# A change to a kernel

A Trainium2 kernel in raw Bass. Each change is traced through the code before it is run; then its result is given, and at the end why.

## The inputs

The reference program's inputs, by name, type and shape:

~~~text
x: float32 [6250, 128]
src: int32 [200000]
dst: int32 [200000]
edge_type_32: int32 [200000]
edge_weight: float32 [200000]
edge_weight1: float32 [200000, 1]
L0_gnn_W1: float32 [128, 256]
L0_gnn_b1: float32 [128]
L0_gnn_W2: float32 [128, 256]
L0_gnn_b2: float32 [128]
L1_gnn_weight: float32 [8, 128, 128]
L1_gnn_w_comp: float32 [32, 8]
L1_gnn_bias_param: float32 [128]
~~~

## The kernel

This version passes the check below. Parts that the changes do not touch are left out, as marked.

~~~python
import numpy as np
import concourse.bass as bass
from concourse import mybir
from contextlib import ExitStack
P = 128
N, E, D = 6250, 200000, 128
RELS, BASES = 32, 8
NBLK = -(-N // P)
NPAD = NBLK * P
NFULL = N // P
NREST = N - NFULL * P
HI = NPAD // P
TBLK = 13
TILES = 1568
# ... lines 15 to 23 left out
BATCH = 16
RING1 = 32
BY_ACT = 8
BY_POOL = 5
ON_DVE = BATCH - BY_POOL
# ... lines 29 to 31 left out
STEP_TILES = 13
UNIT_TILES = 7
PARTS_OF_STEP = [(0, UNIT_TILES), (UNIT_TILES, STEP_TILES)]
# ... lines 35 to 37 left out
REGION = 346
CLASSES = 7
CLASS_BLOCKS = NBLK // CLASSES
CLASS_TILES = 52
PER = 4
ROUNDS_SORTED = CLASS_TILES // PER
GROUPS = CLASSES * ROUNDS_SORTED
# ... lines 45 to 48 left out
STEPS = (TILES - REGION) // STEP_TILES
# ... lines 50 to 54 left out
F32, I32, F16, BF16 = mybir.dt.float32, mybir.dt.int32, mybir.dt.float16, mybir.dt.bfloat16
# ... lines 56 to 59 left out
CHUNKS = []
for first, sizes, bank0 in PASSES:
    at = first
# ... lines 63 to 68 left out
CHUNK_OF = [c for c, (at, nb, bank) in enumerate(CHUNKS) for j in range(nb)]
COLS_MAX = 13 * P
OUT_BLOCKS = 4
OUT_CHUNKS = [(at, min(OUT_BLOCKS, NBLK - at)) for at in range(0, NBLK, OUT_BLOCKS)]
BLOCK_TILES = E // N
LATEST = 20
EARLIEST = LATEST + 2 * STEP_TILES - 2
NODES_SORTED = REGION * P * N // E
FIRST_G = (NODES_SORTED - 64) // P
LAST_S = (NODES_SORTED + 64) // P
# ... lines 79 to 84 stand in the diff
    return i % CLASSES * ROUNDS_SORTED + i // CLASSES
def ended_in(b):
    if b == NBLK - 1:
        return STEPS - 1
# ... lines 89 to 98 left out
    step, ring, b = EVENTS[n]
    return "kept" if in_both(b) and ring == "gathered" else "joined" if in_both(b) else "rectified"
def reused(n):
    step, ring, b = EVENTS[n]
    return b + RING_BLOCKS <= (NBLK - 1 if ring == "gathered" else LAST_S)
def wraps(n):
    step, ring, b = EVENTS[n]
# ... lines 106 to 108 left out
def events_to(step, what):
    return len([n for n, event in enumerate(EVENTS) if event[0] <= step and what(n)])
CHUNK_DONE = [max(EVENTS[n][0] for n in range(len(EVENTS)) if EVENTS[n][2] // OUT_BLOCKS == c) + 1 for c in range(len(OUT_CHUNKS))]
OUT_ORDER = sorted(range(len(OUT_CHUNKS)), key=lambda c: (CHUNK_DONE[c], c))
OUT_AT = []
for c in OUT_ORDER:
    OUT_AT.append(max(CHUNK_DONE[c], OUT_AT[-1] + 3 if OUT_AT and CHUNK_DONE[c] < STEPS - 2 else CHUNK_DONE[c]))
BLOCK_ORDER = [n for n in range(len(EVENTS)) if consumed(n) != "kept"]
def rectified_through(c):
# ... lines 118 to 127 stand in the diff
    return 2 * k + min(k, TYPED)
def scatter_after(t):
    return FIRST_SCATTER + t * 8 // 11
def rows_until(half):
# ... lines 132 to 137 stand in the diff
    return STEP_TILES * step + PARTS_OF_STEP[i][1] + wraps_to(step - 1, "gathered")
def added_wide(step, i):
    return PER * min(step, GROUPS) + i + 1 + wraps_to(step - 1, "sorted")
# ... lines 141 to 154 left out
def regular(nc, flag, x, src, dst, etype, w, w1, lin1, b1, lin2, b2, Wrel, wcomp, brel, out):
    with ExitStack() as ctx:
        def sb(name, shape, dt=F32):
            return ctx.enter_context(nc.sbuf_tensor(name, shape, dt))
        def sem(name):
            return nc.alloc_semaphore(name=name)
        A_d = nc.dram_tensor("adjacency", [NWIN, M1, P], F32).ap()
        A_rows = A_d.rearrange("w (d h) c -> (w d) (h c)", d=WIN)
        dst_d = nc.dram_tensor("dst_float", [E], F32).ap()
# ... lines 164 to 169 stand in the diff
        rec = sb("rec", [P, 4, TILES])
# ... lines 171 to 174 left out
        ident_h = sb("ident_h", [P, P], F16)
# ... lines 176 to 185 left out
        rel_of = sb("rel_of", [P, 2])
# ... lines 187 to 197 left out
        def cut(at, n):
            return arena[:, at:at + n]
# ... lines 200 to 233 left out
        XS = X[:].rearrange("p k c -> p (k c)").bitcast(BF16).rearrange("p (k h c) -> p k h c", h=2, c=D)
        LOW = cut(13696, NBLK * D // 2).bitcast(BF16).rearrange("p (k c) -> p k c", c=D)
# ... lines 236 to 243 left out
        ST2 = [h1_flat[:, j * HALF_ST2:(j + 1) * HALF_ST2].bitcast(BF16).rearrange("p (k e) -> p k e", e=PER * P) for j in range(2)]
        GT = [unused[:, j * 512:(j + 1) * 512] for j in range(2)]
        G2 = [cut(17280 + j * PER * D, PER * D).rearrange("p (t c) -> p t c", c=D) for j in range(2)]
        HR2 = [h1_flat[:, 3584 + j * 512:4096 + j * 512] for j in range(2)]
# ... lines 248 to 255 stand in the diff
        RANK = h1_flat[:, 1664:1664 + CLASSES * REGION].rearrange("p (k t) -> p k t", t=REGION)
# ... lines 257 to 264 left out
        SORTED = cut(19840, PER * P * 4)[0:GROUPS, :]
        SORTED_of = SORTED.rearrange("p (c e a) -> p c e a", c=PER, a=4)
        NODE = cut(21888, NBLK)
# ... lines 268 to 274 stand in the diff
        LOCN = cut(12928, PER * P)[0:GROUPS, :].rearrange("p (c e) -> p c e", c=PER)
        PS = ctx.enter_context(nc.psum_tensor("PS", [P, 8 * 512], F32))
        def bank(b, n=512, off=0):
            return PS[:, b * 512 + off:b * 512 + off + n]
# ... lines 279 to 333 left out
        s_hT = sem("nodes_multiplied_T")
        s_h1 = sem("hidden_made")
        s_h1T = sem("hidden_T_made")
        s_relu = sem("hidden_rectified")
        s_sq = sem("squares_summed")
        s_nrm = sem("norm_rooted")
        s_y = sem("residual_added")
# ... lines 341 to 349 left out
        s_low = sem("x1_low_parts_made")
# ... lines 351 to 359 stand in the diff
        s_u = sem("basis_sums_made")
# ... lines 361 to 364 left out
        s_freed = sem("ring_blocks_zeroed")
# ... lines 366 to 382 left out
        s_locn = sem("wide_places_made")
# ... lines 384 to 391 stand in the diff
        s_c2 = sem("wide_matrix_made")
        block = ctx.enter_context(nc.Block())
        N_SMALL = 16 * 10
        def tiles_of(t, first, parts, n):
# ... lines 396 to 423 left out
        def _(sp):
# ... lines 425 to 452 left out
            for k in range(4):
                sp.dma_start(wcd[k * RELS:(k + 1) * RELS, k, :], wcomp).then_inc(s_small, 16)
# ... lines 455 to 468 left out
            for l in range(2):
                for p, (at, sizes, bank0) in enumerate(PASSES):
                    width = sum(sizes) * P
                    for k in range(NBLK):
                        n = (l * 4 + p) * NBLK + k
                        if n >= 4:
# ... lines 475 to 485 stand in the diff
                    n = len([q for q in range(4) if t + 4 * q < STEP_TILES and tile + 4 * q < WHOLE])
# ... lines 487 to 492 stand in the diff
                if at + nb <= NFULL:
                    sp.dma_start(rows(out, at, nb), HY2[m % 2][:, 0:nb * P].rearrange("p (b c) -> p b c", c=D)).then_inc(s_out[m % 2], 16)
# ... lines 495 to 501 stand in the diff
                sp.dma_start(rows(x1_d, at, nb), in_blocks(made_in(c), nb)).then_inc(s_x1, 16)
            def residual_loaded(m):
                at, nb = OUT_CHUNKS[OUT_ORDER[m]]
                if m == 0:
                    for j in range(2):
                        sp.wait_ge(s_x1p[j], 16 * (KEPT_CHUNK // 2))
                    sp.wait_ge(s_x1, 16 * (len(CHUNKS) - KEPT_CHUNK))
# ... lines 509 to 512 left out
            for s in range(2, STEPS):
                while OUT_AT[kept] + 6 <= s:
                    stored(kept)
                    kept += 1
# ... lines 517 to 522 stand in the diff
                    residual_loaded(j)
                loaded = max(loaded, min(m + 2, len(OUT_ORDER)))
# ... lines 525 to 528 left out
        def _(pool):
# ... lines 530 to 537 left out
            nc.gpsimd.iota(iota[:], [[1, P]], base=0, channel_multiplier=0, allow_small_or_imprecise_dtypes=True).then_inc(s_iota, 1)
            nc.gpsimd.iota(vwin[:, 0, :], [[P * WIN, WBLK]], base=0, channel_multiplier=WIN, allow_small_or_imprecise_dtypes=True).then_inc(s_iota, 1)
# ... lines 540 to 630 left out
        def _(act):
# ... lines 632 to 691 left out
            for a, t in enumerate((SRC, LOC, ET, NORM)):
# ... lines 693 to 697 left out
                nc.scalar.activation(R4[:, :, a], t[:, 0:REGION], ACT.Copy).then_inc(s_r4, 1)
# ... lines 699 to 701 left out
            for h in PARTS:
                n = min(P, REGION - h * P)
                nc.scalar.activation(TOTALS[0:n, :, h], bank(7, CLASSES, 256 + h * CLASSES)[0:n, :], ACT.Copy).then_inc(s_totc, 1)
            for c, (at, nb, b) in enumerate(CHUNKS):
                n = nb * P
                act.wait_ge(s_hT, c + 1)
                nc.scalar.activation(XT[:, cols(at, nb)], bank(7, n), ACT.Relu, bias=bcol[:, 0:1]).then_inc(s_h1T, 1)
# ... lines 709 to 711 left out
                nc.scalar.activation(H1[:, at:at + nb, :].rearrange("p a b -> p (a b)"), bank(b, n), ACT.Copy).then_inc(s_h1, 1)
# ... lines 713 to 719 stand in the diff
                act.wait_ge(s_hT, len(CHUNKS) + c + 1)
# ... lines 721 to 735 left out
            def applied(c):
                at, nb, b = CHUNKS[c]
                h = c % 2
                act.wait_ge(s_shift, c - KEPT_CHUNK + 1)
# ... lines 740 to 743 left out
            def halved(c):
                at, nb, b = CHUNKS[c]
                act.wait_ge(s_ln, c + 1)
                nc.scalar.activation(XS[:, at:at + nb, 0, :], in_blocks(made_in(c), nb), ACT.Copy).then_inc(s_high, 1)
                act.wait_ge(s_left, c + 1)
                nc.scalar.activation(XS[:, at:at + nb, 1, :], in_blocks(left_in(c), nb), ACT.Copy).then_inc(s_mid, 1)
            for p in range(4):
# ... lines 751 to 764 left out
                for c in PASS_CHUNKS[p][-2:]:
                    if c < KEPT_CHUNK:
                        halved(c)
# ... lines 768 to 783 stand in the diff
                    act.wait_ge(s_u, UNIT[i - 2, "turn", 0] + 1)
                nc.scalar.activation(GT[i % 2], bank(2), ACT.Copy).then_inc(s_gc, 1)
            def turned_copied(i):
                n = UNIT[i, "turn", 0]
                act.wait_ge(s_u, n + 1)
                if i >= 2:
                    act.wait_ge(s_u, UNIT[i - 2, "wide", PER - 1] + 1)
                nc.scalar.activation(G2[i % 2].rearrange("p t c -> p (t c)"), bank(UNIT_BANKS[n % 4]), ACT.Copy).then_inc(s_turned, 1)
            def block_taken(n):
                step, ring, b = EVENTS[n]
                act.wait_ge(s_bp, n + 1)
                if consumed(n) == "kept":
                    nc.scalar.activation(kept_part(b), product_at(), ACT.Copy).then_inc(s_kept, 1)
                else:
                    c = b // OUT_BLOCKS
                    earlier = [o for o in range(len(OUT_CHUNKS)) if o < c and messages_of(o) is messages_of(c)]
                    if earlier:
                        act.wait_ge(s_ft, OUT_ORDER.index(earlier[-1]) + 1)
# ... lines 802 to 807 left out
                if reused(n):
# ... lines 809 to 811 left out
                    nc.scalar.activation(sums, zero[:, 0:1].unsqueeze(2).to_broadcast([P, BASES, width]), ACT.Copy).then_inc(s_freed, 1)
            def rooted(m):
                at, nb = OUT_CHUNKS[OUT_ORDER[m]]
                h = m % 2
# ... lines 816 to 842 stand in the diff
            pe.wait_ge(s_ident, 2)
# ... lines 844 to 906 left out
            def weight_sums(c):
# ... lines 908 to 910 left out
                pe.wait_ge(s_acc, (p + 1) * NBLK)
# ... lines 912 to 916 left out
            def linear(l, c):
# ... lines 918 to 921 left out
                if l:
# ... lines 923 to 929 stand in the diff
                        pe.wait_ge(s_relu, c)
                nc.tensor.matmul(bank(to, n), WT_sb[:, 2 * l, :], XT[:, cols(at, nb)], start=True, stop=False)
                nc.tensor.matmul(bank(to, n), WT_sb[:, 2 * l + 1, :], NT[c % 2][:, 0:n], start=False, stop=True).then_inc(s_hT, 1)
# ... lines 933 to 960 left out
            def sorted_transposed():
                pe.wait_ge(s_locn, 1)
                pe.wait_ge(s_sorted, 16)
                pe.wait_ge(s_y, PASS_CHUNKS[3][0])
# ... lines 965 to 971 stand in the diff
            for l in range(2):
                for p, (at, sizes, bank0) in enumerate(PASSES):
                    before = (l, p - 1) if p else (l - 1, 3)
                    for k in range(NBLK):
                        n = (l * 4 + p) * NBLK + k
                        pe.wait_ge(s_ld[n % 4], 16 * (n // 4 + 1))
                        if k == 0 and l * 4 + p >= 2:
# ... lines 979 to 981 left out
                            else:
                                pe.wait_ge(s_y, done - len(CHUNKS))
                        if l and p == 0:
                            pe.wait_ge(s_h1, CHUNK_OF[k] + 1)
# ... lines 986 to 1011 left out
            for c in final:
# ... lines 1013 to 1057 stand in the diff
                    if kind == "tile":
                        pe.wait_ge(s_addg, added_tiles(step, i))
                    elif kind == "wide":
# ... lines 1061 to 1063 left out
            def tiles_summed(s, i):
# ... lines 1065 to 1067 left out
                pe.wait_ge(s_c, half + 1)
                pe.wait_ge(s_gath[half % HELD_UNITS], 16 * rows_until(half))
                first, end = PARTS_OF_STEP[i]
# ... lines 1071 to 1074 left out
            def sources_turned(i):
                n = UNIT[i, "turn", 0]
                unit_bank_free(n)
                pe.wait_ge(s_gc, i + 1)
                for c in range(PER):
                    last = nc.tensor.transpose(bank(UNIT_BANKS[n % 4], P, c * P), GT[i % 2][:, c * P:(c + 1) * P], ident[:])
                last.then_inc(s_u, 1)
            def wide_summed(i, c):
                n = UNIT[i, "wide", c]
                unit_bank_free(n)
                pe.wait_ge(s_turned, i + 1)
                pe.wait_ge(s_c2, i + 1)
                nc.tensor.matmul(bank(UNIT_BANKS[n % 4], WIDE_BASIS), G2[i % 2][:, c, :], C2[i % 2][:, c, :, :].rearrange("p b j -> p (b j)"),
                                 start=True, stop=True).then_inc(s_u, 1)
            def block_multiplied(n):
# ... lines 1090 to 1096 left out
                    else:
                        pe.wait_ge(s_act, len([m for m in range(n) if consumed(m) != "kept"]))
# ... lines 1099 to 1144 stand in the diff
        @block.vector
        def _(dve):
# ... lines 1147 to 1229 left out
            def batch(n):
                if n >= 2:
                    dve.wait_ge(s_bmm, (n - 1) * BATCH // GROUP)
                first = n % 2 * BATCH
                part, whole, rest = slice(first, first + ON_DVE), slice(first, first + BATCH), slice(first + BY_ACT, first + ON_DVE)
# ... lines 1235 to 1302 left out
            def wide_places():
# ... lines 1304 to 1314 left out
                link(nc.vector.tensor_scalar(begun[:, 3:4], begun[:, 2:3], float(RING_NODES - WIDE), None, ALU.add))
# ... lines 1316 to 1321 stand in the diff
                junk = cut(13440, PER * P // 2).bitcast(BF16)[0:GROUPS, :]
                flat = LOCN.rearrange("p c e -> p (c e)")
                link(nc.vector.tensor_scalar(junk, flat, float(WIDE), None, ALU.is_ge, ALU.add, accum_out=bad[0:GROUPS, 7:8]))
                link(nc.vector.tensor_scalar(junk, flat, FAR - N, None, ALU.is_ge, ALU.add, accum_out=bad[0:GROUPS, 10:11]))
# ... lines 1326 to 1336 left out
                nc.vector.tensor_scalar(TABLE2, TABLE2, RING_NODES - 1, None, ALU.bitwise_and).then_inc(s_tab2, 1)
# ... lines 1338 to 1405 left out
            def spread(t, k, n):
                return t.unsqueeze(2).to_broadcast([P, k, n])
            def numbers(k, n):
                return iota[:, 0:n].unsqueeze(1).to_broadcast([P, k, n])
# ... lines 1410 to 1422 stand in the diff
            def matrix(s):
                if s:
                    dve.wait_ge(s_c, 2 * s)
# ... lines 1426 to 1433 stand in the diff
                    ks, n = slice(first, end), end - first
                    nc.vector.tensor_tensor(C[s % 2][:, ks, :, :], coef[:, ks, :].unsqueeze(3).to_broadcast([P, n, BASES, SPAN]),
                                            PLACE[:, ks, :].unsqueeze(2).to_broadcast([P, n, BASES, SPAN]), ALU.mult).then_inc(s_c, 1)
            def wide_matrix(i):
                q = group_of(i)
                if i:
                    dve.wait_ge(s_c2, i)
                link(nc.vector.tensor_tensor(PLACE2, numbers(PER, WIDE), spread(LOC2[:, q, :], PER, WIDE), ALU.is_equal))
# ... lines 1442 to 1452 stand in the diff
                    last = nc.vector.tensor_scalar(ST2[i % 2][:, k, :], SROW[i % 2], NODE[:, k:k + 1], None, ALU.is_equal)
                last.then_inc(s_st2, 1)
            def heads_loaded(values):
                return nc.values_load_multi_w_load_instructions(
                    values, engines=(mybir.EngineType.DVE,), min_val=0, max_val=RING_NODES - 1,
                    skip_runtime_bounds_check_because="the table holds numbers masked to the ring's size")[1]
            def tile_heads(s, i):
                first, end = PARTS_OF_STEP[i]
                return heads_loaded(table[0:1, REGION + s * STEP_TILES + first:REGION + s * STEP_TILES + end])
            def tile_added(s, i, j, base):
                n = UNIT[s, "tile", i]
                if j == 0:
                    dve.wait_ge(s_u, n + 1)
                count = added_tiles(s, i) - PARTS_OF_STEP[i][1] + PARTS_OF_STEP[i][0] + j
                if count:
                    dve.wait_ge(s_addg, count)
                a = SUMS_G[:, :, bass.ds(base, SPAN)]
                nc.vector.tensor_tensor(a, a, bank(UNIT_BANKS[n % 4], BASIS, j * BASIS).rearrange("p (b j) -> p b j", j=SPAN), ALU.add).then_inc(s_addg, 1)
            def wide_added(i, c, base):
                n = UNIT[i, "wide", c]
                dve.wait_ge(s_u, n + 1)
                count = added_wide(i, c) - 1
                if count:
# ... lines 1476 to 1491 stand in the diff
                if ring == "gathered":
                    dve.wait_ge(s_addg, added_after(step - 1, ring) + STEP_TILES + len(before))
# ... lines 1494 to 1502 left out
            def summed(m):
                at, nb = OUT_CHUNKS[OUT_ORDER[m]]
                n, h = nb * P, m % 2
                dve.wait_ge(s_ft, m + 1)
                dve.wait_ge(s_resid[h], 16 * (m // 2 + 1))
                nc.vector.tensor_tensor(HY2[h][:, 0:n], bank(3, n), HY2[h][:, 0:n], ALU.add).then_inc(s_y, 1)
                dve.wait_ge(s_y, len(CHUNKS) + m + 1)
                for j in range(nb):
                    link(nc.vector.bn_stats(bn[:, h, j, :], HY2[h][:, j * P:(j + 1) * P]))
                for j in range(nb):
                    link(nc.vector.bn_aggr(mv[:, h, j, :], bn[:, h, j, :]))
                dve.sem_inc(s_var, 1)
# ... lines 1515 to 1522 left out
                dve.sem_inc(s_ln, 1)
# ... lines 1524 to 1563 stand in the diff
    return not (isinstance(count, int) and count == 0)
# ... lines 1565 to 1582 left out
        self.wide = self.bins + 1
# ... lines 1584 to 1591 left out
SPARE = SORTS[1].tiles - E // P + 1
# ... lines 1593 to 1596 left out
def general(nc, flag, x, src, dst, etype, w, w1, lin1, b1, lin2, b2, Wrel, wcomp, brel, out):
    with ExitStack() as ctx:
        def sb(name, shape, dt=F32):
            return ctx.enter_context(nc.sbuf_tensor("general_" + name, shape, dt))
        def sem(name):
            return ctx.enter_context(nc.semaphore("general_" + name))
        rec_d = [nc.dram_tensor("general_by_source", [P * SORTS[0].tiles, 4], I32).ap(),
                 nc.dram_tensor("general_by_destination", [E + P * SPARE, 4], I32).ap()]
# ... lines 1605 to 1609 left out
        S = [sb(f"S{s}", [P, SORTS[s].tiles, 4], I32) for s in range(2)]
        Sf = [t[:].bitcast(F32) for t in S]
        X = sb("X", [P, NBLK, D])
# ... lines 1613 to 1619 left out
        ident_h = sb("ident_h", [P, P], F16)
# ... lines 1621 to 1679 left out
        def bank(b, n=512, off=0):
            return PS[:, b * 512 + off:b * 512 + off + n]
# ... lines 1682 to 1773 left out
                sp.dma_start(S[0][:, 0:RING, :], by_tile[:, 0:RING, :]).then_inc(srt[0]["first"], 16)
# ... lines 1775 to 1852 left out
        def _(act):
            with irregular(act):
# ... lines 1855 to 1946 left out
                def relations(i):
                    act.wait_ge(d["relT"], i + 1)
                    nc.scalar.activation(relT.rearrange("p a b -> p (a b)"), bank(0), ACT.Copy).then_inc(d["relTc"], 1)
# ... lines 1950 to 1984 left out
        def _(pe):
            with irregular(pe):
# ... lines 1987 to 2005 left out
                    nc.tensor.matmul(bank(s, cells), comp[:], oh[:, k, 0:cells], start=False, stop=True, skip_group_check=True).then_inc(d["summed"], 1)
# ... lines 2007 to 2102 left out
                def relations(i):
                    pe.wait_ge(d["rel"], i + 1)
                    for q in range(4):
                        last = nc.tensor.matmul(bank(0, P, q * P), rel[:, q * QUART:(q + 1) * QUART, :].rearrange("p a b -> p (a b)"), ident_h[:], start=True, stop=True)
                    last.then_inc(d["relT"], 1)
                def coefficients(i):
                    pe.wait_ge(d["relTc"], i + 1)
                    for q in range(4):
                        last = nc.tensor.matmul(bank(1, 32, q * 32), relT[:, q, :], wcd[:].rearrange("p a b -> p (a b)"), start=True, stop=True)
                    last.then_inc(d["coef"], 1)
# ... lines 2113 to 2150 left out
        def _(dve):
            with irregular(dve):
# ... lines 2153 to 2193 left out
                def starts(s):
                    st, d, L = SORTS[s], srt[s], SORTS[s].lanes
                    tiles, incl, ones_r, first = (tot[:, j, 0:st.bins] for j in range(4))
# ... lines 2197 to 2421 left out
                def spread(t, n):
                    return t.unsqueeze(2).to_broadcast([P, RING, n])
                def numbers(n):
                    return iota_f[:, 0:n].unsqueeze(1).to_broadcast([P, RING, n])
                def relations(i):
                    dve.wait_ge(d["rec"][0], i + (1 + R0[2]))
                    nc.vector.tensor_tensor(rel, numbers(RELS), spread(rringf[:, :, 3], RELS), ALU.is_equal).then_inc(d["rel"], 1)
                def coefficients(i):
                    if due(i * 4):
                        dve.wait_ge(d["cmat"], i * 4)
                    nc.vector.tensor_tensor(place, numbers(DWIN), spread(rringf[:, :, 1], DWIN), ALU.is_equal).then_inc(d["node"], 1)
                    dve.wait_ge(d["coef"], i + 1)
                    nc.vector.tensor_tensor(cn, bank(1, P).rearrange("p (t b) -> p t b", b=BASES),
                                            spread(rringf[:, :, 2], BASES), ALU.mult).then_inc(d["coefn"], 1)
# ... lines 2436 to 2492 left out
def kernel(**inputs):
# ... lines 2494 to 2497 left out
    for name in _INS:
# ... lines 2499 to 2502 left out
        args.append(nc.dram_tensor(f"in_{name}", a.shape, mybir.dt.from_np(a.dtype), kind="ExternalInput").ap())
    args.append(nc.dram_tensor("out_0", (N, D), F32, kind="ExternalOutput").ap())
    build(nc, *args)
    return run_bass_kernel_spmd(nc, [arrays], core_ids=[0]).results[0]["out_0"]
~~~

## The check

Each version is built for the chip and then run in the instruction-level simulator with its race detector on. The run must end, and the outputs must be finite and agree with the reference within bounds. A version can fail by a data race, a semaphore race, a deadlock, NaN or inf, wrong values, a read of memory that it has not written, or a refusal by the build. The simulator fills memory that was never written with NaN and refuses most reads of bytes that still belong to an earlier tile.

## Change 1, to the kernel above

~~~diff
--- before.py
+++ after.py
@@ -79,6 +79,7 @@
 AHEAD_S, EARLY_S = 112, 116
 UNIT_BANKS = [0, 1, 5, 6]
 KEPT_CHUNK = 10
+SOURCE_PARTS = [(0, 3), (3, 5), (5, CLASS_BLOCKS)]
 def sorted_begun(r):
     return max(AHEAD_S * r - EARLY_S, 0) // P
 def group_of(i):
@@ -118,10 +119,14 @@
     return len([n for n in BLOCK_ORDER if n <= max(m for m in BLOCK_ORDER if EVENTS[m][2] // OUT_BLOCKS == c)])
 UNITS = []
 for step in range(STEPS):
-    parts = [("tile", 0), ("tile", 1)]
+    if step == 0:
+        UNITS.append((0, "turn", 0))
+    UNITS.append((step, "tile", 0))
     if step < GROUPS:
-        parts = [("tile", 0), ("turn", 0), ("tile", 1)] + [("wide", i) for i in range(PER)]
-    UNITS += [(step, kind, i) for kind, i in parts]
+        UNITS += [(step, "wide", i) for i in range(PER)]
+    UNITS.append((step, "tile", 1))
+    if step + 1 < GROUPS:
+        UNITS.append((step + 1, "turn", 0))
 UNIT = {u: n for n, u in enumerate(UNITS)}
 TYPED = -(-REGION // P)
 def copies_to(k):
@@ -132,6 +137,8 @@
     return sum(PARTS_OF_STEP[n % 2][1] - PARTS_OF_STEP[n % 2][0] for n in range(half % HELD_UNITS, half + 1, HELD_UNITS))
 def groups_to(step):
     return min(step + 1, GROUPS)
+def marked_to(step):
+    return 2 * (step + 1) + groups_to(step)
 def wraps_to(step, ring):
     return events_to(step, lambda n: EVENTS[n][1] == ring and wraps(n))
 def added_tiles(step, i):
@@ -164,6 +171,8 @@
         rec_d = nc.dram_tensor("edge_records", [E, 3], F32).ap()
         rec2_d = nc.dram_tensor("sorted_records", [SLOTS + REGION * P, 4], F32).ap()
         x1_d = nc.dram_tensor("x1_table", [NPAD, D], F32).ap()
+        srow_d = nc.dram_tensor("sorted_source_rows", [GROUPS, PER * P], F16).ap()
+        srel_d = nc.dram_tensor("sorted_relations", [GROUPS, PER * P], F16).ap()
         X = sb("X", [P, NBLK, D])
         XT = sb("XT", [P, NPAD])
         H1 = sb("H1", [P, NBLK, D])
@@ -248,8 +257,9 @@
         HY2 = [h1_flat[:, 4608 + j * 512:5120 + j * 512] for j in range(2)]
         HR_SORTED, HR_MIXED = cut(20352, 512), cut(19840, 512)
         PLACE = XT[:, 5368:5368 + STEP_TILES * SPAN].rearrange("p (t j) -> p t j", j=SPAN)
-        REL2 = XT[:, 4240:4304].bitcast(F16).rearrange("p (t r) -> p t r", r=RELS)
-        RELT2 = XT[:, 4304:4432]
+        ETB2 = [XT[:, 5504 + j * 64:5568 + j * 64].bitcast(F16) for j in range(2)]
+        RELT2 = [XT[:, 5632 + j * P:5760 + j * P] for j in range(2)]
+        COEF = [XT[:, 5888 + j * 136:6024 + j * 136] for j in range(2)]
         SROW = [XT[:, 4432 + j * 256:4688 + j * 256].bitcast(F16) for j in range(2)]
         PLACE2 = XT[:, 4944:4944 + PER * WIDE].rearrange("p (t j) -> p t j", j=WIDE)
         KEPT = XT[:, 5112:5112 + (LAST_S - FIRST_G + 1) * P]
@@ -268,7 +278,8 @@
         EDGE_OF_CLASS = cut(21937, CLASSES + 1)
         PADS = cut(20700, 4 * PAD_RUN).rearrange("p (t a) -> p t a", a=4)
         SRCN = cut(21952, PER * P // 2).bitcast(F16)[0:GROUPS, :]
-        LOC2, ET2, NORM2 = (cut(22208 + j * GROUPS * PER, GROUPS * PER).rearrange("p (q c) -> p q c", c=PER) for j in range(3))
+        LOC2, NORM2 = (cut(22208 + j * GROUPS * PER, GROUPS * PER).rearrange("p (q c) -> p q c", c=PER) for j in range(2))
+        RELN = cut(22208 + 2 * GROUPS * PER, PER * P // 2).bitcast(F16)[0:GROUPS, :]
         TABLE2 = cut(16832, GROUPS * PER)[0:1, :].bitcast(I32)
         PARTS = range(TYPED)
         TOTALS = cut(23664, 14).bitcast(BF16)[:, 0:CLASSES * TYPED].rearrange("p (k h) -> p k h", h=TYPED)
@@ -351,9 +362,9 @@
         s_zero = sem("rings_zeroed")
         s_rel = sem("relations_marked")
         s_etb = [sem(f"types_spread{j}") for j in range(2)]
-        s_relT = sem("relations_transposed")
-        s_relc = sem("relations_copied")
+        s_etb2 = [sem(f"sorted_types_spread{j}") for j in range(2)]
         s_coef = sem("coefficients_multiplied")
+        s_coefc = sem("coefficients_copied")
         s_place = sem("places_scaled")
         s_c = sem("matrix_made")
         s_gath = [sem(f"nodes_gathered{j}") for j in range(HELD_UNITS)]
@@ -384,8 +395,9 @@
         s_sortt = sem("sorted_transposed")
         s_tab2 = sem("wide_heads_kept")
         s_sortcp = sem("sorted_copied")
-        s_srow = sem("source_rows_spread")
-        s_srowc = sem("source_rows_copied")
+        s_rown = sem("sorted_rows_made")
+        s_rowd = sem("sorted_rows_stored")
+        s_srow = [sem(f"source_rows_spread{j}") for j in range(2)]
         s_st2 = sem("sources_marked")
         s_gs = sem("sources_multiplied")
         s_gc = sem("sources_copied")
@@ -475,11 +487,20 @@
                             sp.wait_ge(s_dmm, n - 3)
                             sp.wait_ge(s_acc, min(n - 3, 4 * NBLK))
                         sp.dma_start(AB[n % 4][:, 0:width], A_rows[k * P:(k + 1) * P, at * P:at * P + width]).then_inc(s_ld[n % 4], 16)
+                        if n == 8 * NBLK - 6:
+                            sp.wait_ge(s_rown, 1)
+                            sp.dma_start(srow_d, SRCN).then_inc(s_rowd, 16)
+                            sp.dma_start(srel_d, RELN).then_inc(s_rowd, 16)
             def types_spread(s):
                 if s == 0:
-                    sp.wait_ge(s_sortcp, 3)
+                    sp.wait_ge(s_sortcp, 2)
+                    sp.wait_ge(s_rowd, 32)
                 if s >= 2:
-                    sp.wait_ge(s_rel, 2 * (s - 1))
+                    sp.wait_ge(s_rel, marked_to(s - 2))
+                if s < GROUPS:
+                    first = group_of(s) * PER * P
+                    for c in range(PER):
+                        sp.dma_start(ETB2[s % 2][c * RELS:(c + 1) * RELS, :], bass.AP(srel_d.tensor, first + c * P, [[0, RELS], [1, P]])).then_inc(s_etb2[s % 2], 16)
                 for t in range(4):
                     to = ETB[s % 2][t * RELS:(t + 1) * RELS, :].rearrange("r (q e) -> r q e", e=P)
                     tile = REGION + s * STEP_TILES + t
@@ -487,6 +508,10 @@
                     sp.dma_start(to[:, 0:n, :], bass.AP(etype.tensor, tile * P, [[0, RELS], [4 * P, n], [1, P]])).then_inc(s_etb[s % 2], 16)
                     if t + 4 * n < STEP_TILES and tile + 4 * n == WHOLE:
                         sp.dma_start(to[:, n, 0:HALF_TILE], bass.AP(etype.tensor, WHOLE * P, [[0, RELS], [1, HALF_TILE]])).then_inc(s_etb[s % 2], 16)
+            def source_rows_spread(i):
+                if i >= 2:
+                    sp.wait_ge(s_st2, i - 1)
+                sp.dma_start(SROW[i % 2], bass.AP(srow_d.tensor, group_of(i) * PER * P, [[0, P], [1, PER * P]])).then_inc(s_srow[i % 2], 16)
             def stored(m):
                 at, nb = OUT_CHUNKS[OUT_ORDER[m]]
                 sp.wait_ge(s_ln, len(CHUNKS) + m + 1)
@@ -495,7 +520,9 @@
                 else:
                     sp.dma_start(out[NFULL * P:N, :], HY2[m % 2][0:NREST, 0:D]).then_inc(s_out[m % 2], 16)
             types_spread(0)
+            source_rows_spread(0)
             types_spread(1)
+            source_rows_spread(1)
             for c in range(KEPT_CHUNK, len(CHUNKS)):
                 at, nb, b = CHUNKS[c]
                 sp.wait_ge(s_ln, c + 1)
@@ -517,6 +544,8 @@
                 while loaded < len(OUT_ORDER) and OUT_AT[loaded] <= s and loaded < kept + 2:
                     residual_loaded(loaded)
                     loaded += 1
+                if s < GROUPS:
+                    source_rows_spread(s)
                 types_spread(s)
             for m in range(kept, len(OUT_ORDER)):
                 for j in range(loaded, min(m + 2, len(OUT_ORDER))):
@@ -713,7 +742,7 @@
             def sorted_copied():
                 act.wait_ge(s_tab2, 1)
                 n = GROUPS * PER
-                for t, at in ((LOC2, bank(7, n)), (ET2, bank(3, n)), (NORM2, bank(0, n))):
+                for t, at in ((LOC2, bank(7, n)), (NORM2, bank(0, n))):
                     nc.scalar.activation(t, at.rearrange("p (c q) -> p q c", c=PER), ACT.Copy).then_inc(s_sortcp, 1)
             def hidden(c):
                 n, h = CHUNKS[c][1] * P, c % 2
@@ -768,16 +797,13 @@
                 if p == 2:
                     sorted_copied()
             nch = len(CHUNKS)
-            def relations_copied(i):
-                act.wait_ge(s_relT, i + 1)
-                if i:
-                    act.wait_ge(s_coef, i)
-                nc.scalar.activation(RELT2[0:PER * RELS, :], bank(7, P, 256)[0:PER * RELS, :], ACT.Copy).then_inc(s_relc, 1)
-            def rows_copied(i):
-                act.wait_ge(s_srow, i + 1)
-                if i >= 2:
-                    act.wait_ge(s_st2, i - 1)
-                nc.scalar.activation(SROW[i % 2], bank(3), ACT.Copy).then_inc(s_srowc, 1)
+            def coefficients_copied(s):
+                act.wait_ge(s_coef, s + 1)
+                if s >= 2:
+                    act.wait_ge(s_c, 2 * (s - 1))
+                    act.wait_ge(s_c2, groups_to(s - 2))
+                n = (STEP_TILES + (PER if s < GROUPS else 0)) * BASES
+                nc.scalar.activation(COEF[s % 2][:, 0:n], bank(7, n), ACT.Copy).then_inc(s_coefc, 1)
             def sources_copied(i):
                 act.wait_ge(s_gs, i + 1)
                 if i >= 2:
@@ -816,27 +842,25 @@
                 act.wait_ge(s_var, nch + m + 1)
                 nc.scalar.activation(st[:, h, 3, 0:nb], mv[:, h, 0:nb, 1], ACT.Sqrt, bias=eps_ln[:, 0:1]).then_inc(s_std, 1)
             act.wait_ge(s_const, 4)
-            rows_copied(0)
-            relations_copied(0)
-            rows_copied(1)
+            coefficients_copied(0)
+            coefficients_copied(1)
             sources_copied(0)
-            relations_copied(1)
-            for s in range(OUT_AT[-1] + 2):
+            turned_copied(0)
+            sources_copied(1)
+            for s in range(OUT_AT[-1] + 3):
                 if KEPT_CHUNK + s < len(CHUNKS):
                     halved(KEPT_CHUNK + s)
-                if s + 2 < GROUPS:
-                    rows_copied(s + 2)
-                if s < GROUPS:
-                    turned_copied(s)
                 for n in events_in(s - 1):
                     block_taken(n)
                 for m in range(len(OUT_ORDER)):
                     if OUT_AT[m] == s - 1:
                         rooted(m)
+                if s + 2 < GROUPS:
+                    sources_copied(s + 2)
+                if s + 2 < STEPS:
+                    coefficients_copied(s + 2)
                 if s + 1 < GROUPS:
-                    sources_copied(s + 1)
-                if s + 2 < GROUPS:
-                    relations_copied(s + 2)
+                    turned_copied(s + 1)
         @block.tensor
         def _(pe):
             pe.wait_ge(s_const, 4)
@@ -923,7 +947,7 @@
                     to = turned_bank(c)
                     pe.wait_ge(s_h1T, len(CHUNKS))
                     if c == PASS_CHUNKS[3][0]:
-                        pe.wait_ge(s_sortcp, 3)
+                        pe.wait_ge(s_sortcp, 2)
                     if c > len(PASS_CHUNKS[0]) + 1:
                         pe.wait_ge(s_relu, c - 1)
                     elif to == 7 and c:
@@ -965,7 +989,6 @@
                 few = ident[0:GROUPS, 0:GROUPS]
                 for c in range(PER):
                     nc.tensor.transpose(bank(7, GROUPS, c * GROUPS), LOCN[:, c, :], few)
-                    nc.tensor.transpose(bank(3, GROUPS, c * GROUPS), SORTED_of[:, c, :, 2], few)
                     nc.tensor.transpose(bank(0, GROUPS, c * GROUPS), SORTED_of[:, c, :, 3], few)
                     nc.tensor.matmul(bank(1, GROUPS, c * GROUPS)[0:1, :], SORTED_of[:, c, 0, 1:2], few, start=True, stop=True)
                 nc.tensor.matmul(bank(7, 1, 500), ones[:], bad[:, 12:13], start=True, stop=True).then_inc(s_sortt, 1)
@@ -1013,45 +1036,32 @@
                 if c + 1 in final:
                     linear(1, c + 1)
                 turned(1, c)
-            def relations(i):
-                pe.wait_ge(s_rel, 2 * (i + 1))
-                if i:
-                    pe.wait_ge(s_c, 2 * i)
-                    pe.wait_ge(s_c2, i)
-                nc.tensor.matmul(bank(7, P, 256)[0:PER * RELS, :], REL2.rearrange("p a b -> p (a b)"), ident_h[:], start=True, stop=True).then_inc(s_relT, 1)
             def coefficients(s):
-                pe.wait_ge(s_rel, 2 * (s + 1))
+                pe.wait_ge(s_rel, marked_to(s))
                 if s:
-                    pe.wait_ge(s_c, 2 * s)
-                    pe.wait_ge(s_c2, groups_to(s - 1))
+                    pe.wait_ge(s_coefc, s)
                 if s < GROUPS:
-                    pe.wait_ge(s_relc, s + 1)
-                    nc.tensor.matmul(bank(7, PER * BASES, STEP_TILES * BASES), RELT2[0:PER * RELS, :],
+                    nc.tensor.matmul(bank(7, PER * BASES, STEP_TILES * BASES), RELT2[s % 2],
                                      wcd[0:PER * RELS, 0:PER, :].rearrange("p a b -> p (a b)"), start=True, stop=True)
                 for q in range(-(-STEP_TILES // 4)):
                     k = min(4, STEP_TILES - 4 * q)
                     last = nc.tensor.matmul(bank(7, k * BASES, q * 4 * BASES), RELT[s % 2][0:k * RELS, q * P:(q + 1) * P],
                                             wcd[0:k * RELS, 0:k, :].rearrange("p a b -> p (a b)"), start=True, stop=True)
                 last.then_inc(s_coef, 1)
-            def source_rows(i):
-                if i:
-                    pe.wait_ge(s_srowc, i)
-                else:
-                    pe.wait_ge(s_sortcp, 3)
-                pe.wait_ge(s_y, len(CHUNKS) + transposed[0])
-                q = group_of(i)
-                nc.tensor.matmul(bank(3, PER * P), ident_h[0:GROUPS, q:q + 1].to_broadcast([GROUPS, P]), SRCN, start=True, stop=True).then_inc(s_srow, 1)
-            def sources(i):
-                pe.wait_ge(s_st2, i + 1)
-                if i:
-                    pe.wait_ge(s_gc, i)
+            def sources(i, part):
+                if part == 0:
+                    pe.wait_ge(s_st2, i + 1)
+                    if i:
+                        pe.wait_ge(s_gc, i)
                 first = group_of(i) // ROUNDS_SORTED * CLASS_BLOCKS
-                pe.wait_ge(s_low, CHUNK_OF[first + CLASS_BLOCKS - 1] + 1)
-                for j in range(CLASS_BLOCKS):
-                    for a, part in enumerate((XS[:, first + j, 0, :], XS[:, first + j, 1, :], LOW[:, first + j, :])):
-                        last = nc.tensor.matmul(bank(2), part, ST2[i % 2][:, j, :],
+                begin, end = SOURCE_PARTS[part]
+                pe.wait_ge(s_low, CHUNK_OF[first + end - 1] + 1)
+                for j in range(begin, end):
+                    for a, rows_part in enumerate((XS[:, first + j, 0, :], XS[:, first + j, 1, :], LOW[:, first + j, :])):
+                        last = nc.tensor.matmul(bank(2), rows_part, ST2[i % 2][:, j, :],
                                                 start=(j == 0 and a == 0), stop=(j == CLASS_BLOCKS - 1 and a == 2))
-                last.then_inc(s_gs, 1)
+                if end == CLASS_BLOCKS:
+                    last.then_inc(s_gs, 1)
             def unit_bank_free(n):
                 if n >= 4:
                     step, kind, i = UNITS[n - 4]
@@ -1099,46 +1109,47 @@
                 for a in range(BASES):
                     last = nc.tensor.matmul(product_at(), Wr[:, a, :], ring_block(ring, b)[:, a, :], start=(a == 0), stop=(a == BASES - 1))
                 last.then_inc(s_bp, 1)
-            transposed = [0]
             def result_transposed(m):
                 c = OUT_ORDER[m]
                 at, nb = OUT_CHUNKS[c]
                 pe.wait_ge(s_act, rectified_through(c))
                 pe.wait_ge(s_y, len(CHUNKS) + m)
-                pe.wait_ge(s_srowc, groups_to(OUT_AT[m] + 2))
                 for j in range(nb):
                     last = nc.tensor.transpose(bank(3, P, j * P), messages_of(c)[:, j * P:(j + 1) * P], ident[:])
                 last.then_inc(s_ft, 1)
-                transposed[0] += 1
             pe.wait_ge(s_relu, len(CHUNKS))
             pe.wait_ge(s_y, len(CHUNKS))
-            source_rows(0)
-            relations(0)
             coefficients(0)
-            source_rows(1)
-            sources(0)
-            relations(1)
+            coefficients(1)
+            for i in range(2):
+                for part in range(len(SOURCE_PARTS)):
+                    sources(i, part)
+                if i == 0:
+                    sources_turned(0)
             pe.wait_ge(s_zero, 2)
             for s in range(OUT_AT[-1] + 1):
                 if s < STEPS:
                     tiles_summed(s, 0)
-                if s + 1 < STEPS:
-                    coefficients(s + 1)
                 if s + 2 < GROUPS:
-                    source_rows(s + 2)
+                    sources(s + 2, 0)
                 if s < GROUPS:
-                    sources_turned(s)
+                    wide_summed(s, 0)
+                    wide_summed(s, 1)
+                if s + 2 < GROUPS:
+                    sources(s + 2, 1)
                 for n in events_in(s - 1):
                     block_multiplied(n)
-                if s + 1 < GROUPS:
-                    sources(s + 1)
+                if s < GROUPS:
+                    wide_summed(s, 2)
+                    wide_summed(s, 3)
                 if s < STEPS:
                     tiles_summed(s, 1)
-                if s < GROUPS:
-                    for c in range(PER):
-                        wide_summed(s, c)
                 if s + 2 < GROUPS:
-                    relations(s + 2)
+                    sources(s + 2, 2)
+                if s + 2 < STEPS:
+                    coefficients(s + 2)
+                if s + 1 < GROUPS:
+                    sources_turned(s + 1)
                 for m in range(len(OUT_ORDER)):
                     if OUT_AT[m] == s:
                         result_transposed(m)
@@ -1316,6 +1327,7 @@
                 link(nc.vector.tensor_scalar(base_of[:, CLASSES - 1:CLASSES], base_of[:, CLASSES - 1:CLASSES], float(CLASS_BLOCKS * P), None, ALU.mult))
                 dve.wait_ge(s_sorted, 16)
                 link(nc.vector.tensor_scalar(SRCN.rearrange("p (c e) -> p c e", c=PER), SORTED_of[:, :, :, 0], base_of[0:GROUPS, CLASSES - 1:CLASSES], None, ALU.subtract))
+                nc.vector.tensor_copy(RELN.rearrange("p (c e) -> p c e", c=PER), SORTED_of[:, :, :, 2]).then_inc(s_rown, 1)
                 link(nc.vector.memset(bad[:, 7:12], 0.0))
                 for c in range(PER):
                     link(nc.vector.tensor_scalar(LOCN[:, c, :], SORTED_of[:, c, :, 1], SORTED_of[:, c, 0, 1:2], None, ALU.subtract))
@@ -1410,13 +1422,12 @@
             def of_step(t, s):
                 return t[:, REGION + s * STEP_TILES:REGION + (s + 1) * STEP_TILES]
             def relations(s):
-                if s < GROUPS:
-                    if s:
-                        dve.wait_ge(s_relT, s)
-                    nc.vector.tensor_tensor(REL2, numbers(PER, RELS), spread(ET2[:, group_of(s), :], PER, RELS), ALU.is_equal)
-                dve.wait_ge(s_etb[s % 2], 64 * (s // 2 + 1) + (16 if s == STEPS - 1 else 0))
                 if s >= 2:
                     dve.wait_ge(s_coef, s - 1)
+                if s < GROUPS:
+                    dve.wait_ge(s_etb2[s % 2], 16 * PER * (s // 2 + 1))
+                    nc.vector.tensor_scalar(RELT2[s % 2], ETB2[s % 2], rel_of[:, 1:2], None, ALU.is_equal).then_inc(s_rel, 1)
+                dve.wait_ge(s_etb[s % 2], 64 * (s // 2 + 1) + (16 if s == STEPS - 1 else 0))
                 full, last = STEP_TILES // 4 * P, STEP_TILES % 4 * RELS
                 nc.vector.tensor_scalar(RELT[s % 2][:, 0:full], ETB[s % 2][:, 0:full], rel_of[:, 1:2], None, ALU.is_equal).then_inc(s_rel, 1)
                 nc.vector.tensor_scalar(RELT[s % 2][0:last, full:full + P], ETB[s % 2][0:last, full:full + P], rel_of[0:last, 1:2], None, ALU.is_equal).then_inc(s_rel, 1)
@@ -1426,8 +1437,8 @@
                 link(nc.vector.tensor_tensor(PLACE, numbers(STEP_TILES, SPAN), spread(of_step(LOC, s), STEP_TILES, SPAN), ALU.is_equal))
                 nc.vector.tensor_tensor(PLACE, PLACE, spread(of_step(NORM, s), STEP_TILES, SPAN), ALU.mult).then_inc(s_place, 1)
                 dve.wait_ge(s_place, s + 1)
-                dve.wait_ge(s_coef, s + 1)
-                coef = bank(7, STEP_TILES * BASES).rearrange("p (t b) -> p t b", b=BASES)
+                dve.wait_ge(s_coefc, s + 1)
+                coef = COEF[s % 2][:, 0:STEP_TILES * BASES].rearrange("p (t b) -> p t b", b=BASES)
                 if s >= 2:
                     dve.wait_ge(s_u, UNIT[s - 2, "tile", 1] + 1)
                 for first, end in PARTS_OF_STEP:
@@ -1442,11 +1453,12 @@
                 link(nc.vector.tensor_tensor(PLACE2, PLACE2, spread(NORM2[:, q, :], PER, WIDE), ALU.mult))
                 if i >= 2:
                     dve.wait_ge(s_u, UNIT[i - 2, "wide", PER - 1] + 1)
-                coef = bank(7, PER * BASES, STEP_TILES * BASES).rearrange("p (t b) -> p t b", b=BASES)
+                dve.wait_ge(s_coefc, i + 1)
+                coef = COEF[i % 2][:, STEP_TILES * BASES:(STEP_TILES + PER) * BASES].rearrange("p (t b) -> p t b", b=BASES)
                 nc.vector.tensor_tensor(C2[i % 2], coef.unsqueeze(3).to_broadcast([P, PER, BASES, WIDE]),
                                         PLACE2.unsqueeze(2).to_broadcast([P, PER, BASES, WIDE]), ALU.mult).then_inc(s_c2, 1)
             def sources(i):
-                dve.wait_ge(s_srowc, i + 1)
+                dve.wait_ge(s_srow[i % 2], 16 * (i // 2 + 1))
                 if i >= 2:
                     dve.wait_ge(s_gs, i - 1)
                 for k in range(CLASS_BLOCKS):
@@ -1476,16 +1488,8 @@
                     dve.wait_ge(s_adds, count)
                 a = SUMS_S[:, :, bass.ds(base, WIDE)]
                 nc.vector.tensor_tensor(a, a, bank(UNIT_BANKS[n % 4], WIDE_BASIS).rearrange("p (b j) -> p b j", j=WIDE), ALU.add).then_inc(s_adds, 1)
-            def rest_added(s):
-                wide = heads_loaded(TABLE2[:, PER * group_of(s):PER * (group_of(s) + 1)]) if s < GROUPS else []
-                freed = events_to(s - 1, reused)
-                if freed:
-                    dve.wait_ge(s_freed, freed)
-                for j, base in enumerate(tile_heads(s, 1)):
-                    tile_added(s, 1, j, base)
-                    c = j - (PARTS_OF_STEP[1][1] - PARTS_OF_STEP[1][0] - PER)
-                    if wide and c >= 0:
-                        wide_added(s, c, wide[c])
+            def wide_heads(s):
+                return heads_loaded(TABLE2[:, PER * group_of(s):PER * (group_of(s) + 1)]) if s < GROUPS else []
             def wrapped(n):
                 step, ring, b = EVENTS[n]
                 before = [m for m in events_in(step) if m < n and EVENTS[m][1] == ring and wraps(m)]
@@ -1524,40 +1528,57 @@
             dve.wait_ge(s_ln, len(CHUNKS))
             dve.wait_ge(s_node, 2 * len(CHUNKS))
             relations(0)
+            relations(1)
             sources(0)
             matrix(0)
             wide_matrix(0)
-            relations(1)
             sources(1)
+            relations(2)
+            sources(2)
             dve.wait_ge(s_zero, 2)
-            for s in range(OUT_AT[-1] + 2):
+            first = tile_heads(0, 0)
+            for s in range(OUT_AT[-1] + 3):
                 if KEPT_CHUNK + s < len(CHUNKS):
                     split(KEPT_CHUNK + s)
                 if s < STEPS:
-                    for j, base in enumerate(tile_heads(s, 0)):
+                    for j, base in enumerate(first):
                         tile_added(s, 0, j, base)
                 if s + 1 < STEPS:
                     matrix(s + 1)
+                if s < STEPS:
+                    wide, rest = wide_heads(s), tile_heads(s, 1)
+                for m in range(len(OUT_ORDER)):
+                    if OUT_AT[m] == s - 1:
+                        summed(m)
+                if s < GROUPS:
+                    wide_added(s, 0, wide[0])
+                    wide_added(s, 1, wide[1])
                 if s + 1 < GROUPS:
                     wide_matrix(s + 1)
-                if s + 2 < GROUPS:
-                    sources(s + 2)
-                if s + 2 < STEPS:
-                    relations(s + 2)
                 for n in events_in(s - 1):
                     if consumed(n) == "joined":
                         joined(n)
                 for m in range(len(OUT_ORDER)):
-                    if OUT_AT[m] == s - 1:
+                    if OUT_AT[m] == s - 2:
                         normalized(m)
                 if s < STEPS:
-                    rest_added(s)
+                    freed = events_to(s - 1, reused)
+                    if freed:
+                        dve.wait_ge(s_freed, freed)
+                    if s < GROUPS:
+                        wide_added(s, 2, wide[2])
+                        wide_added(s, 3, wide[3])
+                    for j, base in enumerate(rest):
+                        tile_added(s, 1, j, base)
                 for n in events_in(s):
                     if wraps(n):
                         wrapped(n)
-                for m in range(len(OUT_ORDER)):
-                    if OUT_AT[m] == s:
-                        summed(m)
+                if s + 3 < GROUPS:
+                    sources(s + 3)
+                if s + 1 < STEPS:
+                    first = tile_heads(s + 1, 0)
+                if s + 3 < STEPS:
+                    relations(s + 3)
 def up(n, m):
     return -(-n // m) * m
 def due(count):
~~~

### Trace

1. The diff, hunk by hunk.
- Constants: `SOURCE_PARTS` is added. `UNITS` is reordered and changes the use of banks 0, 1, 5, 6. `marked_to` is added.
- DRAM: `srow_d` and `srel_d`, both [GROUPS, 512] F16.
- SBUF: `REL2` leaves. In XT, `ETB2` takes 5504..5632, `RELT2` 5632..5888 and `COEF` 5888..6160. `ET2` leaves the arena and `RELN` enters.
- Semaphores: `s_relT`, `s_relc` and `s_srowc` go. `s_etb2[2]`, `s_coefc`, `s_rown`, `s_rowd` and `s_srow[2]` come in.
- SP: two stores at n = 8*NBLK-6. `types_spread` also fills `ETB2`, and `source_rows_spread` fills `SROW`.
- ACT: the relation and row copies go, `coefficients_copied` comes in, and the loop is reordered.
- PE: `sorted_transposed` loses the bank 3 transposes, `relations` and `source_rows` go, `sources` is split in three, and the loop is reordered.
- DVE: `RELN` is made, relations write `RELT2`, coefficients are read from `COEF`, and the loop is reordered.

2. Extents in XT. NBLK = ceil(6250/128) = 49, so NPAD = 6272 and 6160 fits. NODES_SORTED = 346*128*6250/200000 = 1384, FIRST_G = 1320//128 = 10 and LAST_S = 1448//128 = 11, so `KEPT` ends at 5112+256 = 5368. `PLACE` takes 13*SPAN from there. Seven tiles of 8*SPAN fit one 512-column bank, so SPAN is at most 9 and `PLACE` ends by 5485, below 5504. `COEF` needs (13+4)*8 = 136 columns, exactly its size. The new buffers do not overlap one another.

3. Arena: GROUPS = 7*13 = 91, so each old table has 364 columns. `RELN` starts at 22936 and ends at 23192, inside the old `ET2`/`NORM2` extent ending at 23300. `RELN` is written from `SORTED_of` after `s_sorted`, and the store waits for `s_rown` 1. The broadcasts wait for `s_rowd` 32, the full total of both stores. DRAM write before read is therefore closed by a full completion count.

4. Units. PE issues turn 0 in the prologue, then tile 0, wide 0 and 1, wide 2 and 3, tile 1, and the turn of s+1. `UNITS` lists turn 0, tile 0, wide 0..3, tile 1, turn 1. The bank numbers follow issue order. At step 90 the next turn is dropped in both places (`step + 1 < GROUPS`, `s + 1 < GROUPS`).

5. Does the prologue lock up? DVE `relations(0)` and `relations(1)` raise `s_rel` to 3 and 6 without waiting for `s_coef`. PE `coefficients(0)` needs 3. `coefficients(1)` needs 6 and `s_coefc` 1, which ACT gives after `s_coef` 1. `matrix(0)` needs `s_coefc` 1, `wide_matrix(0)` the same. `sources(1, 0)` on PE needs `s_gc` 1, copied by ACT after `s_gs` 1. DVE `relations(2)` needs `s_coef` 1. `turned_copied(0)` follows PE's `sources_turned(0)`. The printed waits show no cycle there.

6. Who else uses XT while the new DMAs write it? Previously `SROW` was written by ACT after a PE matmul placed behind `pe.wait_ge(s_relu, len(CHUNKS))`, `pe.wait_ge(s_y, len(CHUNKS))`. That chain left with `rows_copied`. XT also holds the transposed hidden layer: ACT writes `XT[:, cols(at, nb)]` with Relu, and PE `linear` reads `XT[:, cols(at, nb)]` as its moving operand for l = 1 as well, after `s_h1T` reaches len(CHUNKS).

Columns 5504..5632 are block 43. A pass is at most 13 blocks wide (`COLS_MAX = 13 * P`), so three passes cover at most blocks 0..38, and block 43 belongs to pass 3, the last one of layer 1.

7. Does SP wait for that pass's `linear` before filling `ETB2`? The SP order is: last adjacency load n = 391, then `types_spread(0)`. The load waits `s_dmm` >= 388 and `s_acc` >= min(388, 196) = 196. `types_spread(0)` then waits `s_sortcp` 2 and `s_rowd` 32, and, s being below 2, nothing on `s_rel`. With 0 < GROUPS it starts four DMAs into `ETB2[0]`, XT columns 5504..5568 on all 128 partitions.

8. Could `s_sortcp` 2 stand for the finished reads? It is raised in `sorted_copied`, called on ACT at `p == 2`, and PE itself waits for it before pass 3's first `linear`: `if c == PASS_CHUNKS[3][0]: pe.wait_ge(s_sortcp, 2)`. So it precedes those reads. `s_rowd` 32 comes from stores issued at n = 386, and `s_rown` from `wide_places` before PE's `sorted_transposed`, which waits on `LOCN`. Neither follows pass 3. `s_acc` 196 is only layer 0's count as the cap shows.

9. Could the last load imply it? PE consumes load 391 after `pe.wait_ge(s_ld[n % 4], 16 * (n // 4 + 1))`, and pass 3's aggregation must end before its `NT` exists (`weight_sums` waits `s_acc` for the pass). `linear` for block 43 reads that `NT`. Hence that read comes after load 391 has landed, while SP's next DMAs are issued right behind it. The Trainium skill's DMA page says the completion semaphore is the ordering a kernel author has, and none on the PE side is waited for. The two accesses to XT 5504..5568 are unordered, and the DMA would probably land first.

10. The same holds next door. `types_spread(1)` fills 5568..5632 without a further wait. `source_rows_spread(0)` and `(1)` write 4432..4688 and 4688..4944 without a wait when i < 2. Blocks of those columns lie around passes 2 and 3, whose exact bounds are in a left-out line. `RELT2` and `COEF` are safe in contrast: DVE writes `RELT2` after `s_ln` and `s_node` totals, and `COEF` follows that through `s_rel` and `s_coef`.

11. Later reuse. `ETB2[0]` at s = 2 waits `marked_to(0)` = 3, after all three marks of step 0. `SROW` at i = 2 waits `s_st2` 1. `COEF` at s = 2 waits `s_c` 2 and `s_c2` 1. These close.

12. Weighing: steady-state handoffs hold by their counts. The first fill of `ETB2` in XT has no wait covering PE's last layer 1 reads of the same columns, on every schedule. The forecast is a data race between SP's DMA writes and the matmuls of `linear(1, c)` in pass 3; wrong numbers would follow from the same overwrite, behind the race.

Verdict before the run: it fails with a data race (chance of passing: 8 in 100).

### Result

The version failed with a data race.

~~~text
RaceCondition: Single-core race (core 0)
READ(XT) without proper synchronization with prior op WRITE(XT) that updates source_rows_spread1 to 16, but this READ only waited on source_rows_spread1 >= 0. The prior op is SDMA packets on HWDGE queue of SP (qSPDynamicHW) engines 0,1,2,3,4,5,6,7,8,9,10,11,12,13,14,15 (#643 on engine 0).
Prior Instruction I-1679 :  SP DMACopy out=[dt.float16@XT_set+9376:[[12544, 128], [1, 512]]] in=[dt.float16@sorted_source_rows_set+6656:[[0, 128], [1, 512]]] queue=qSPDynamicHW mode=Copy oob_is_err=True cce_op=AluOpType.bypass single_packet=False ant_dge_precooked=True  update:S[source_rows_spread1]+=16
Current Instruction I-20825 :  PE Matmult wait:S[hidden_rectified]>=9 out=[dt.float32@PS_set+3584:[[4096, 128], [1, 512]]] in=[dt.float32@XT_set+4736:[[6272, 128], [1, 512]], dt.float32@WT_sb_set+256:[[512, 128], [1, 128]]] start_tensor_calc=True stop_tensor_calc=False tile_size=(128, 128) tile_position=(0, 0) 
~~~

## Trying a fix

Steps 9 and 10 found it. XT_set+9376 in F16 is column 4688, `SROW[1]`, filled under `source_rows_spread1`. I-20825 reads columns 4736 to 5248 in `linear(1, c)`; its `hidden_rectified` 9 is PE's own wait. SP needs layer 1's finished count before any first fill.

~~~diff
--- before.py
+++ after.py
@@ -496,4 +496,5 @@
                     sp.wait_ge(s_sortcp, 2)
                     sp.wait_ge(s_rowd, 32)
+                    sp.wait_ge(s_y, len(CHUNKS))
                 if s >= 2:
                     sp.wait_ge(s_rel, marked_to(s - 2))
~~~

`s_y` at `len(CHUNKS)` follows every `linear(1, c)` through rectifying and turning, and SP's order carries it to both `ETB2` and both `SROW` fills. Its later increments come from DVE, after the counted ones. Layer 1 should need nothing SP issues afterwards, since the late chunks stay live into the main loop. Remaining risk: a left-out wait on the x1 stores, or a second fault in the reordered loops. Chance of passing: 77 in 100.

The patched version passed the check.

The run confirms that the added order closes the reported race and shows no second fault; the patched version was not run on a chip. The patch cures the fault. `s_y` asks for more than the last XT read: `s_hT` at twice `len(CHUNKS)` would be narrower. The `ETB` fills now wait too, which the message does not ask for. That `s_y` follows rectifying and turning rests partly on left-out lines.

## Why change 1 failed

Before the change `rows_copied` wrote `SROW` on ACT after a PE matmul issued behind the `s_relu` and `s_y` totals; that was the protection. The deciding rule is on the Trainium skill's DMA page: the DMA engines wait on no semaphore, so SP must wait before it dispatches the fill. A chip would be harmed too: the matmul can read overwritten hidden values (not run).

The trace in hindsight. The trace's forecast was right, and steps 7 to 10 decided it. The message names a buffer that step 10 listed second, rather than `ETB2`; the `ETB2` fills lack the same order, and the patched version's `s_y` wait, placed before them in SP's order, covers them as well.

Step 10 is likely false for one buffer: "The same holds next door" includes `source_rows_spread(0)`. `SROW[0]`, 4432..4688, ends in block 36, while the reported read starts at block 37. Those earlier chunks are likely covered: `sorted_transposed` waits `s_y` for `PASS_CHUNKS[3][0]` before `s_sortcp` can rise, the link to `s_tab2` being left out.

Step 10 left the pass bounds to an omitted line; step 9's "would probably land first" was a guess, which the reported write-then-read order bears out for `SROW[1]`. Step 9's parenthesis is also wrong: `weight_sums` waits for at most 4 * NBLK = 196 of `s_acc`, the count that step 8 gives to layer 0, so that wait shows nothing about layer 1's pass 3. The point rests on PE's program order instead, since the `for c in final:` loop follows the loop that waits for every load.

To carry over. When a buffer that overlays older data changes from being filled by a compute engine to being filled by DMA, list the waits the old writer inherited from its producers, and check that the DMA queue's first fill is ordered after the last reader of the old data, by a wait of its own or through a chain of waits.
